# A change to a kernel

A Trainium2 kernel in raw Bass for eight cores. Each change is traced through the code before it is run; then its result is given, and at the end why.

## The inputs

The reference program's inputs, by name, type and shape, before any split over the cores:

~~~text
L0_attn_x: float32 [8, 2048, 1024]
L0_attn_time_decay: float32 [64]
L0_attn_time_first: float32 [64]
L0_attn_key_w: float32 [64, 1024]
L0_attn_value_w: float32 [64, 1024]
L0_attn_output_w: float32 [1024, 64]
L0_attn_time_shift_gates: float32 [1024]
L0_attn_ln_w: float32 [1024]
L0_attn_ln_b: float32 [1024]
L0_ffn_W1: float32 [4096, 1024]
L0_ffn_b1: float32 [4096]
L0_ffn_W2: float32 [1024, 4096]
L0_ffn_b2: float32 [1024]
L1_attn_W_x: float32 [2048, 1024]
L1_attn_b_x: float32 [2048]
L1_attn_W_dt: float32 [1024, 1024]
L1_attn_b_dt: float32 [1024]
L1_attn_A_log: float32 [1024]
L1_ffn_weight: float32 [1024, 1024]
~~~

## The kernel

This version passes the check below. Parts that the changes do not touch are left out, as marked.

~~~python
import contextlib
import numpy as np
import ml_dtypes
import concourse.bass as bass
import concourse.mybir as mybir
from concourse.bass_utils import run_bass_kernel_spmd
F32 = mybir.dt.float32
BF16 = mybir.dt.bfloat16
FP8 = mybir.dt.float8e4
I32 = mybir.dt.int32
Alu = mybir.AluOpType
Act = mybir.ActivationFunctionType
AxX = mybir.AxisListType.X
NPBF = ml_dtypes.bfloat16
M23 = 1.5 * 2.0 ** 23
FMAX = float((2 - 2.0 ** -23) * 2.0 ** 127)
P_MIN = float((2 - 2.0 ** -23) * 2.0)
E_LO = float(np.expm1(0.001))
E_HI = float(np.expm1(1.0))
T5 = float(np.float32(np.tanh(5.0)))
B, S, D, N, FF = 8, 2048, 1024, 64, 4096
DC = D // 128
J = FF // 128
G = 4
GW = S // G
TT = GW // 128
class Chain:
    def __init__(self, sem):
        self.sem, self.n = sem, 0
    def __call__(self, ins):
        ins.then_inc(self.sem, 1)
        self.n += 1
        return self.n
def build_core():
    nc = bass.Bass("TRN2", target_bir_lowering=False)
    ins, outs = {}, {}
    def I(name, shape, dt=F32):
        ins[name] = nc.dram_tensor(name, shape, dt, kind="ExternalInput").ap()
        return ins[name]
# ... lines 40 to 51 left out
    xnsp = nc.dram_tensor("xnspill", [128, DC, GW], BF16, kind="Internal").ap()
    outs["outT"] = nc.dram_tensor("outT", [D, S], F32, kind="ExternalOutput").ap()
    outT = outs["outT"]
    with contextlib.ExitStack() as EX:
        E = EX.enter_context
        fence = E(nc.sbuf_tensor("fence", [128, 212800], mybir.dt.uint8))
        BASE = 16512
        ZU = 1024
        XB = ZU + 32 * 4096
        Y = XB + 4 * 8192
        YT = Y + 8192
        YX = YT + 9 * 2048
        CB = YX + 3 * 2048 + 2 * 2048 + 2048 + 4096 + 2048
        HOLE = ZU + 31 * 4096 + 3072
        def at(name, off, shape, dt):
            return nc.alloc_sbuf_tensor_at(name, shape, dt, offset=BASE + off)
        w1all = at("w1f", ZU, [128, J * 1024], F32)
# ... lines 69 to 73 left out
        X = [at("xslot%d" % g, XB + 8192 * g, [128, DC, GW], BF16) for g in range(G)]
        SOFF = (Y, Y + 4096, YT + 6 * 2048, XB, XB + 4096, YT, YT + 2 * 2048, YT + 4 * 2048)
        stg = [at("stage%d" % k, SOFF[k], [128, 1024], F32) for k in range(8)]
        L = {n: at("l1_" + n, YT + 2048 * i, [128, GW], F32) for i, n in
# ... lines 78 to 89 left out
        dump2 = at("absdump2", YX + 5 * 2048, [128, D], BF16)
# ... lines 91 to 97 left out
        AT = {n: at("at_" + n, YT + 2048 * i, [N, GW], F32) for i, n in
# ... lines 99 to 106 left out
        scl = at("scl", o + 2080, [128, 24], F32)
        absc = at("absc", o + 2176, [128, 80], F32)
# ... lines 109 to 122 left out
        WN = ("w1", "w2", "dt", "x", "f")
        wsum = {n: scl[:, i:i + 1] for i, n in enumerate(WN)}
        wscl = {n: scl[:, 8 + i:9 + i] for i, n in enumerate(WN)}
        wrec = {n: scl[:, 16 + i:17 + i] for i, n in enumerate(WN)}
        hcar, pcar, mcar = car[:, 0:8], car[:, 8:16], car[:, 16:24]
        ps = E(nc.psum_tensor("ps", [128, 4096], F32))
        def bank(b):
            return ps[:, 512 * b:512 * (b + 1)]
        def pair(b):
            return ps[:, 512 * b:512 * (b + 2)]
        def sem(name):
            return E(nc.semaphore(name))
        s_const, s_kvin, s_owin = sem("const_in"), sem("kv_in"), sem("ow_in")
        s_xin = [sem("x_in%d" % t) for t in range(16)]
        s_w1in = [sem("w1_in%d" % k) for k in range(8)]
        s_S = [sem("stage_in%d" % k) for k in range(8)]
        s_spill, s_xback = sem("xn_spilled"), sem("xn_back")
        s_xr, s_xst = [sem("xr_in%d" % k) for k in range(8)], [sem("x1_out%d" % k) for k in range(8)]
        s_acc = [sem("y_added%d" % k) for k in range(2)]
        s_a0, s_d0, s_su, s_ow = sem("act_setup"), sem("dve_setup"), sem("setup_mm"), sem("ow_cast")
        s_bn, s_rs, s_nm, s_xt = sem("ln1_stat"), sem("ln1_rstd"), sem("ln1_nmr"), sem("ln1_norm")
        s_tp, s_ev, s_eva = sem("ln1_tr"), sem("ln1_evac_dve"), sem("ln1_evac_act")
        s_mtp, s_mtd, s_xs, s_sq, s_kvm = sem("mix_half_pool"), sem("mix_half_dve"), sem("mix_made"), sem("mix_sq"), sem("kv_mm")
        s_am, s_dp, s_stb = sem("attn_act"), sem("attn_dve"), sem("states_bf")
        s_ab1, s_abs2, s_absa, s_absd = sem("abs_w1"), sem("abs_w2"), sem("abs_l1_act"), sem("abs_l1_dve")
        s_sum, s_scm, s_scd = sem("wsum"), sem("scale_mm"), sem("scale_ready")
        s_tw1, s_td1, s_tw, s_td = sem("w1_int"), sem("w1_tern"), sem("w_int"), sem("w_tern")
# ... lines 150 to 152 left out
        s_t1, s_n1, s_n2, s_amx = sem("ln2_tr"), sem("ln2_norm"), sem("ln2_norm_bf"), sem("ln2_amax")
        s_q1, s_q2, s_dg, s_rho = sem("q_round"), sem("q_bf"), sem("rho_diag"), sem("rho_mm")
        s_t2, s_t3, s_e2, s_e3, s_rrow = sem("xn1_tr"), sem("q_tr"), sem("xn1_evac"), sem("q_evac"), sem("rho_row")
        s_l1 = sem("l1_mm")
        s_z, s_bt, s_ct, s_E, s_dA = sem("z_out"), sem("b_out"), sem("c_out"), sem("e_held"), sem("dta")
        s_ez, s_ln, s_alp, s_tanh, s_gate = sem("exp_z"), sem("dt_made"), sem("alpha"), sem("tanh_c"), sem("gate")
        s_v, s_h, s_abv, s_abh, s_y = sem("v_made"), sem("h_scan"), sem("abs_v"), sem("abs_h"), sem("y_made")
        s_c = sem("dve_chain")
        dv = Chain(s_c)
        blk = E(nc.Block())
        KEEP = 6
        SLOT = {}
        for i in range(J):
            SLOT["a2", i] = (0, 1, 2, 5, 6, 7)[i % 6]
        for T in range(KEEP, J):
            SLOT["t2", T] = (3, 4, 2, 0, 1)[(T - KEEP) % 5]
        for i in range(32):
            SLOT["a1", i] = i % 3
        for b in range(3, 32):
            SLOT["t1", b] = 2 if b == 3 else b % 2
        LOADS = list(SLOT)
        CNT = {k: 16 * len([q for q in LOADS[:n + 1] if SLOT[q] == SLOT[k]]) for n, k in enumerate(LOADS)}
        PREV = {k: ([q for q in LOADS[:n] if SLOT[q] == SLOT[k]] or [None])[-1] for n, k in enumerate(LOADS)}
        def w2_block(T):
            return J - KEEP + T if T < KEEP else T - KEEP
        def l1_block(i):
            return i + 3 if i < 29 else i - 29
        def tern_src(T):
            if T < J:
                return ("a2", J - KEEP + T) if T < KEEP else ("t2", T)
            b = T - J
            return ("a1", 29 + b) if b < 3 else ("t1", b)
        def l1_kind(b):
            return ("dt", "x", "x", "f")[b % 4]
        def l1_col(b):
            c, w = b // 4, b % 4
            return 48 + (c, 8 + c, 16 + c, 24 + c)[w]
        def act_abs(i):
            return i % 4 == 3
        def n_abs(i, act):
            return len([q for q in range(i + 1) if act_abs(q) == act])
        def xk(i):
            return i if i < 8 else (i - 8) % 3
        def xrb(i):
            return xr[xk(i)] if xk(i) < 3 else L[("z", "bu", "v", "c0", "h")[i - 3]]
        def xr_cnt(i):
            return 16 * len([q for q in range(i + 1) if xk(q) == xk(i)])
        def sgb(i):
            return (sg[0], sg[1], L["ha"], L["c1"])[i % 4] if i < 8 else sg[i % 2]
        QS = (3, 0, 1, 2)
        @blk.sync
        def _(e):
            for dst, src in ((identb, c_identb), (identf, c_ident), (onesf, c_ones), (oned, c_oned)):
                e.dma_start(out=dst[:], in_=src).then_inc(s_const, 16)
            e.dma_start(out=vp[:, 0:98], in_=vpk).then_inc(s_const, 16)
            for t in range(16):
                e.dma_start(out=xt[t][:], in_=x_in[t * 128:(t + 1) * 128, :]).then_inc(s_xin[t], 16)
                if t == 7:
                    e.dma_start(out=kvs[:], in_=kvt).then_inc(s_kvin, 16)
                    e.dma_start(out=owf[:], in_=owt).then_inc(s_owin, 16)
            for i in range(8):
                if i >= 5:
                    e.wait_ge(s_xt, 4 * i - 17)
                e.dma_start(out=w1all[:, 4096 * i:4096 * (i + 1)], in_=w1p[:, i * 4096:(i + 1) * 4096]).then_inc(s_w1in[i], 16)
            for key in LOADS:
                kind, i = key
                k = SLOT[key]
                pk, q = PREV[key] or (None, 0)
                if pk is None:
                    if k < 2:
                        e.wait_ge(s_xt, 16)
                    elif k == 2:
                        e.wait_ge(s_ab1, 16)
                    elif k < 5:
                        e.wait_ge(s_f1, J)
                    else:
                        e.wait_ge(s_stb, G)
                elif pk == "a2":
                    if q >= J - KEEP:
                        e.wait_ge(s_td, q - (J - KEEP) + 1)
                    else:
                        e.wait_ge(s_abs2, q + 1)
                elif pk == "t2":
                    e.wait_ge(s_td, q + 1)
                elif pk == "a1":
                    if q >= 29:
                        e.wait_ge(s_td, J + q - 29 + 1)
                    elif act_abs(q):
                        e.wait_ge(s_absa, n_abs(q, True))
                    else:
                        e.wait_ge(s_absd, n_abs(q, False))
                else:
                    e.wait_ge(s_td, J + q + 1)
                if kind == "a2":
                    src = w2p[:, i * 1024:(i + 1) * 1024]
                elif kind == "t2":
                    src = w2p[:, w2_block(i) * 1024:(w2_block(i) + 1) * 1024]
                elif kind == "a1":
                    src = l1p[:, l1_block(i) * 1024:(l1_block(i) + 1) * 1024]
                else:
                    src = l1p[:, i * 1024:(i + 1) * 1024]
                e.dma_start(out=stg[k][:], in_=src).then_inc(s_S[k], 16)
        @blk.tensor
        def _(e):
            e.wait_ge(s_const, 80)
            for t in range(16):
                if t >= 2:
                    if t % 2 == 0:
                        e.wait_ge(s_ev, t // 2)
                    else:
                        e.wait_ge(s_eva, t // 2)
# ... lines 264 to 300 left out
            def scale(b, cols, k):
                e.matmul(ps[:, 512 * b:512 * b + cols.shape[1]], onesf[:], cols, start=True, stop=True)._wait_ge(s_sum, k + 1).then_inc(s_scm, 1)
            scale(3, wsum["w1"], 0)
            def ffn1(g, p):
                q = g * J + p
                if g == 0:
                    e.wait_ge(s_td1, p + 1)
                if p >= 3:
                    e.wait_ge(s_gelu, q - 2)
                b = p % 3
                for c in range(DC):
                    m = e.matmul(bank(b), w1q[p][:, c * 128:(c + 1) * 128], X[g][:, c, :], start=(c == 0), stop=(c == DC - 1))
                m.then_inc(s_f1, 1)
            def ffn2(g, c):
                b = 4 + c % 2
                if c >= 2:
                    e.wait_ge(s_silu, g * DC + c - 1)
                else:
                    e.wait_ge(s_gelu, (g + 1) * J)
                for j in range(J):
                    m = e.matmul(bank(b), w2q[j][:, c * 128:(c + 1) * 128], hq[j][:], start=(j == 0), stop=(j == J - 1))
                m.then_inc(s_f2, 1)
            def omm(g, c, b):
                i = g * DC + c
                e.wait_ge(s_silu, i + 1)
                if c >= 2 and g:
                    e.wait_ge(s_t, i - 1)
                e.matmul(bank(b), owb[:, c * 128:(c + 1) * 128], states[:, g * GW:(g + 1) * GW], start=True, stop=True).then_inc(s_o, 1)
# ... lines 329 to 357 left out
            def tr_norm(g, tt):
                if tt:
                    e.wait_ge(s_n2, 4 * g + tt)
                else:
                    e.wait_ge(s_bn2, 4 * g + 4)
                for c in range(DC):
                    m = e.matmul(ps[:, 2048 + 128 * c:2048 + 128 * (c + 1)], X[g][:, c, tt * 128:(tt + 1) * 128], identb[:],
                                 start=True, stop=True)
                m.then_inc(s_t1, 1)
            def tr_back(g, tt, q):
# ... lines 368 to 371 left out
                src = qt if q else xn1t
                e.wait_ge(s_q2 if q else s_n2, 4 * g + tt + 1)
                for c in range(DC):
                    m = e.matmul(ps[:, 3072 + 128 * c:3072 + 128 * (c + 1)], src[:, c * 128:(c + 1) * 128], identb[:],
                                 start=True, stop=True)
                m.then_inc(s_t3 if q else s_t2, 1)
                if q:
                    e.matmul(ps[:, 1536 + 128 * tt:1536 + 128 * (tt + 1)], onesf[:], diag[:], start=True, stop=True)._wait_ge(
                        s_dg, 4 * g + tt + 1).then_inc(s_rho, 1)
            def ln2_at(g, p):
                if 4 <= p < 8:
                    tr_stat(g, p - 4)
                if p >= 10 and (p - 10) % 4 == 0 and (p - 10) // 4 < TT:
                    tr_norm(g, (p - 10) // 4)
                if p >= 13 and (p - 13) % 4 == 0 and (p - 13) // 4 < TT:
                    tr_back(g, (p - 13) // 4, False)
                if p >= 16 and p % 4 == 0 and (p - 16) // 4 < TT:
                    tr_back(g, (p - 16) // 4, True)
            e.wait_ge(s_scd, 1)
            for p in range(J):
                ffn1(0, p)
            scale(3, wsum["w2"], 1)
            e.wait_ge(s_scd, 2)
            for T in range(J):
                e.wait_ge(s_td, T + 1)
                if T == 0:
                    e.wait_ge(s_gelu, J)
                j = w2_block(T)
                for c in range(DC):
                    m = e.matmul(bank(c), w2q[j][:, c * 128:(c + 1) * 128], hq[j][:], start=(T == 0), stop=(T == J - 1))
                    if T == J - 1:
                        m.then_inc(s_f2, 1)
            e.wait_ge(s_stb, G)
            e.wait_ge(s_ow, 1)
            for c in range(4):
                omm(0, c, c)
            for g in range(1, G):
                for p in range(J):
                    ln2_at(g - 1, p)
                    if g == 1 and p < 3:
                        e.wait_ge(s_t, p + 1)
                    if g == 3 and p == 0:
                        e.wait_ge(s_xback, 16)
                    if g > 1 and p == 0:
                        e.wait_ge(s_gate, (g - 1) * DC)
                    ffn1(g, p)
                    if g == 1 and p < 2:
                        omm(0, 4 + 2 * p, 4 + 2 * p)
                        omm(0, 5 + 2 * p, 5 + 2 * p)
                if g == 1:
                    e.wait_ge(s_n2, 4)
                    scale(4, scl[:, 2:5], 2)
                    e.wait_ge(s_scd, 3)
                e.wait_ge(s_e3, 4 * g)
                e.wait_ge(s_rrow, g)
                e.wait_ge(s_gelu, (g + 1) * J)
                for c in range(DC):
                    if c >= 2:
                        omm(g, c - 2, 6 + c % 2)
                    l1(g - 1, c)
                    ffn2(g, c)
                omm(g, 6, 6)
# ... lines 434 to 441 left out
        def _(e):
# ... lines 443 to 446 left out
            def evac(t):
                b = 4 + 2 * (t % 2)
                g, tt = t // TT, t % TT
                e.tensor_copy(X[g][:, :, tt * 128:(tt + 1) * 128], pair(b).rearrange("p (c t) -> p c t", t=128))._wait_ge(
                    s_tp, t + 1).then_inc(s_ev, 1)
            def stat(t):
                k = t % 4
                if t >= 4:
                    e.wait_ge(s_bn, t - 3)
                e.bn_stats(bst[:, 12 * k:12 * k + 6], xt[t][:, 0:512])._wait_ge(s_xin[t], 16)
                n = dv(e.bn_stats(bst[:, 12 * k + 6:12 * k + 12], xt[t][:, 512:1024]))
                if t >= 4:
                    e.wait_ge(s_xt, t - 3)
                e.bn_aggr(mv[:, 2 * k:2 * k + 2], bst[:, 12 * k:12 * k + 12])._wait_ge(s_c, n).then_inc(s_bn, 1)
            def nmr(q):
                kk = 2 * (q % 2)
                e.wait_ge(s_bn, 2 * q + 2)
                for u in range(2):
                    m = e.scalar_tensor_tensor(rs4[:, 4 + kk + u:5 + kk + u], mv[:, 2 * (kk + u):2 * (kk + u) + 1], -1.0,
                                               rs4[:, kk + u:kk + u + 1], Alu.mult, Alu.mult)._wait_ge(s_rs, 2 * q + 2)
                m.then_inc(s_nm, 1)
            def setup_a():
                e.tensor_scalar(gsig1m, gsig, 1.0, -1.0, Alu.subtract, Alu.mult)._wait_ge(s_a0, 1)
                n = dv(e.scalar_tensor_tensor(aneg, alog, 0.0, atmp, Alu.max, Alu.add)._wait_ge(s_a0, 4))
                e.tensor_scalar(aneg, aneg, -1.0, None, Alu.mult)._wait_ge(s_c, n)
# ... lines 472 to 480 left out
            def setup_b():
                e.wait_ge(s_su, 2)
                e.wait_ge(s_d0, 1)
                for c in range(DC):
                    for h in range(2):
                        m = e.scalar_tensor_tensor(kvp[:, h * 512 + c * N:h * 512 + (c + 1) * N], ps[:, h * N:(h + 1) * N], -1.0 / D,
                                                   kvs[:, h * 512 + c * N:h * 512 + (c + 1) * N], Alu.mult, Alu.add)
                m.then_inc(s_d0, 1)
# ... lines 489 to 503 left out
            def mix_a(n):
                a, c = n // DC, n % DC
                if n == 1:
                    e.wait_ge(s_ev, 8)
                    e.wait_ge(s_eva, 8)
                else:
                    e.wait_ge(s_xs, n - 1)
                e.tensor_scalar(mixt[1][:], X[(a + 2) % G][:, c, :], gsig[:, c:c + 1], None, Alu.mult).then_inc(s_mtd, 1)
            def mix_b(n):
                a, c = n // DC, n % DC
                if n >= 2:
                    e.wait_ge(s_kvm, n - 1)
                e.scalar_tensor_tensor(xs[n % 2][:], X[a][:, c, :], gsig1m[:, c:c + 1], mixt[n % 2][:], Alu.mult, Alu.add)._wait_ge(
                    s_mtd if n % 2 else s_mtp, n // 2 + 1).then_inc(s_xs, 1)
            def post(a, st):
# ... lines 519 to 530 left out
                elif st == 2:
                    e.wait_ge(s_c, dv.n)
                    e.scalar_tensor_tensor(AT["kv"][:], AT["vr"][:], bvv, AT["kr"][:], Alu.add, Alu.mult)._wait_ge(
                        s_am, 4 * a + 4).then_inc(s_dp, 1)
                    if a:
                        e.wait_ge(s_stb, a)
                        n = dv(e.tensor_copy(stc, AT["st"][:, GW - 1:GW]))
                        e.wait_ge(s_c, n)
                    e.tensor_tensor_scan(AT["st"][:], wv.broadcast_to([N, GW]), AT["kv"][:], stc if a else 0.0, Alu.mult, Alu.add)._wait_ge(
                        s_dp, 4 * a + 3).then_inc(s_dp, 1)
            for n in range(32):
# ... lines 542 to 545 left out
                if a and c in (1, 3, 5):
                    post(a - 1, (c - 1) // 2)
            def scale(n, k, src, numel, eps, op1):
                m = dv(e.tensor_reduce(wsum[n], src, AxX, Alu.add))
                e.wait_ge(s_c, m)
                e.nop().then_inc(s_sum, 1)
                return lambda b: scale2(n, k, b, numel, eps, op1)
            def scale2(n, k, b, numel, eps, op1):
                m = dv(e.tensor_scalar(wscl[n], ps[:, 512 * b:512 * b + 1], 1.0 / numel, eps, Alu.mult, op1)._wait_ge(s_scm, k + 1))
                e.reciprocal(wrec[n], wscl[n])._wait_ge(s_c, m).then_inc(s_scd, 1)
            e.wait_ge(s_ab1, 16)
            scale("w1", 0, absc[:, 0:16], D * FF, 1e-8, Alu.max)(3)
            def clip1(p):
                if p:
                    e.wait_ge(s_td1, p)
                e.tensor_scalar(w1q[p][:], w1f[p].bitcast(I32), 1.0, -1.0, Alu.min, Alu.max, saturate=False)._wait_ge(
                    s_tw1, p + 1).then_inc(s_td1, 1)
            def clip(T):
                dst = w2q[w2_block(T)] if T < J else l1q[T - J]
                e.tensor_scalar(dst[:], stg[SLOT[tern_src(T)]].bitcast(I32)[:], 1.0, -1.0, Alu.min, Alu.max, saturate=False)._wait_ge(
                    s_tw, T + 1).then_inc(s_td, 1)
            def absw(col, key, s):
                e.tensor_reduce(absc[:, col:col + 1], stg[SLOT[key]][:], AxX, Alu.add, apply_absolute_value=True)._wait_ge(
                    s_S[SLOT[key]], CNT[key]).then_inc(s, 1)
            for p in range(J):
                clip1(p)
                if p < 3:
                    post(G - 1, p)
                absw(16 + p, ("a2", p), s_abs2)
            e.wait_ge(s_abs2, 32)
            scale("w2", 1, absc[:, 16:48], D * FF, 1e-8, Alu.max)(3)
            for T in range(32):
                clip(T)
            def ep(g, c, b):
                i = g * DC + c
                e.wait_ge(s_o, i + 1)
                e.tensor_mul(sgb(i)[:], bank(b), sgb(i)[:])._wait_ge(s_silu, i + 1).then_inc(s_t, 1)
                e.wait_ge(s_xr[xk(i)], xr_cnt(i))
                e.tensor_add(xrb(i)[:], sgb(i)[:], xrb(i)[:])._wait_ge(s_t, i + 1).then_inc(s_x1, 1)
            def l1_evac(g, c):
                k = g * DC + c
                cb = cbuf[k % 2]
                if k:
                    e.wait_ge(s_alp, k)
                e.wait_ge(s_rrow, g + 1)
                e.scalar_tensor_tensor(L["z"][:], bank(0), wscl["dt"], rrow[:], Alu.mult, Alu.mult)._wait_ge(s_l1, 4 * k + 1).then_inc(s_z, 1)
                e.scalar_tensor_tensor(L["bu"][:], bank(1), wscl["x"], rrow[:], Alu.mult, Alu.mult)._wait_ge(s_l1, 4 * k + 2).then_inc(s_bt, 1)
                n = dv(e.tensor_scalar(L["bu"][:], L["bu"][:], bx[:, c:c + 1], 5.0, Alu.add, Alu.min)._wait_ge(s_bt, k + 1))
                if k >= 2:
                    e.wait_ge(s_acc[k % 2], 16 * (k // 2))
                e.scalar_tensor_tensor(cb[:], bank(2), wscl["x"], rrow[:], Alu.mult, Alu.mult)._wait_ge(s_l1, 4 * k + 3).then_inc(s_ct, 1)
                e.tensor_scalar(L["z"][:], L["z"][:], E_LO, E_HI, Alu.max, Alu.min)._wait_ge(s_ez, k + 1).then_inc(s_E, 1)
                return n
            def l1_rec_a(g, c, n):
                k = g * DC + c
                e.tensor_scalar(L["al"][:], L["z"][:], aneg[:, c:c + 1], -10.0, Alu.mult, Alu.max)._wait_ge(s_ln, k + 1).then_inc(s_dA, 1)
                e.wait_ge(s_c, n)
                return dv(e.scalar_tensor_tensor(L["bu"][:], L["bu"][:], -5.0, L["z"][:], Alu.max, Alu.mult))
            def l1_rec_b(g, c, n):
                k = g * DC + c
                e.wait_ge(s_c, n)
                e.tensor_mul(L["v"][:], L["al"][:], L["bu"][:])._wait_ge(s_alp, k + 1).then_inc(s_v, 1)
                if k:
                    e.wait_ge(s_y, k)
                e.tensor_tensor_scan(L["h"][:], L["al"][:], L["v"][:], hcar[:, c:c + 1] if g else 0.0, Alu.mult, Alu.add)._wait_ge(
                    s_v, k + 1).then_inc(s_h, 1)
                return dv(e.tensor_tensor_scan(L["al"][:], L["al"][:], zero.broadcast_to([128, GW]),
                                               pcar[:, c:c + 1] if g else FMAX, Alu.mult, Alu.add))
            def l1_tail(g, c, n):
                k = g * DC + c
                cb = cbuf[k % 2]
                e.wait_ge(s_abv, k + 1)
                m = dv(e.scalar_tensor_tensor(L["ha"][:], L["ha"][:], P_MIN, L["v"][:], Alu.max, Alu.max)._wait_ge(s_abh, k + 1))
                e.wait_ge(s_c, m)
                m = dv(e.tensor_tensor_scan(L["ha"][:], L["al"][:], L["ha"][:], mcar[:, c:c + 1] if g else 1.0, Alu.mult, Alu.is_ge))
                if g < G - 1:
                    e.wait_ge(s_h, k + 1)
                    e.tensor_copy(hcar[:, c:c + 1], L["h"][:, GW - 1:GW])
                    e.tensor_copy(pcar[:, c:c + 1], L["al"][:, GW - 1:GW])
                e.wait_ge(s_c, m)
                m2 = dv(e.scalar_tensor_tensor(cb[:], cb[:], T5, L["ha"][:], Alu.min, Alu.mult)._wait_ge(s_tanh, k + 1))
                if g < G - 1:
                    e.tensor_copy(mcar[:, c:c + 1], L["ha"][:, GW - 1:GW])
                e.wait_ge(s_h, k + 1)
                m2 = dv(e.scalar_tensor_tensor(cb[:], cb[:], -T5, L["h"][:], Alu.max, Alu.mult)._wait_ge(s_c, m2))
                e.wait_ge(s_c, m2)
                e.tensor_mul(cb[:], cb[:], L["gt"][:])._wait_ge(s_gate, k + 1).then_inc(s_y, 1)
            def stat2(g, tt):
                b = 4 + 2 * (tt % 2)
                e.bn_stats(bst[:, 12 * tt:12 * tt + 6], bank(b))._wait_ge(s_t1s, 4 * g + tt + 1)
                n = dv(e.bn_stats(bst[:, 12 * tt + 6:12 * tt + 12], bank(b + 1)))
                if g:
                    e.wait_ge(s_n2, 4 * g)
                e.bn_aggr(mv[:, 2 * tt:2 * tt + 2], bst[:, 12 * tt:12 * tt + 12])._wait_ge(s_c, n).then_inc(s_bn2, 1)
            def nmr2(g):
                e.wait_ge(s_bn2, 4 * g + 4)
                e.wait_ge(s_rs2, 2 * g + 2)
                for tt in range(TT):
                    m = e.scalar_tensor_tensor(rs4[:, 4 + tt:5 + tt], mv[:, 2 * tt:2 * tt + 1], -1.0, rs4[:, tt:tt + 1], Alu.mult, Alu.mult)
                m.then_inc(s_nm2, 1)
            def amax2(g, tt):
                i = 4 * g + tt
                if i >= 4:
                    e.wait_ge(s_q1, i - 3)
                n = dv(e.tensor_reduce(amx[:, 4 * tt:4 * tt + 1], x1n[tt % 2][:], AxX, Alu.max, apply_absolute_value=True)._wait_ge(s_n1, i + 1))
                n = dv(e.tensor_scalar(amx[:, 4 * tt:4 * tt + 1], amx[:, 4 * tt:4 * tt + 1], 1e-5, None, Alu.max)._wait_ge(s_c, n))
                n = dv(e.reciprocal(amx[:, 4 * tt + 1:4 * tt + 2], amx[:, 4 * tt:4 * tt + 1])._wait_ge(s_c, n))
                m = dv(e.tensor_scalar(amx[:, 4 * tt + 2:4 * tt + 3], amx[:, 4 * tt:4 * tt + 1], 1.0 / 127.0, None, Alu.mult))
                e.tensor_scalar(amx[:, 4 * tt + 1:4 * tt + 2], amx[:, 4 * tt + 1:4 * tt + 2], 127.0, None, Alu.mult)._wait_ge(s_c, n).then_inc(s_amx, 1)
                if i:
                    e.wait_ge(s_rho, i)
                e.tensor_scalar(diag[:], identf[:], amx[:, 4 * tt + 2:4 * tt + 3], None, Alu.mult)._wait_ge(s_c, m).then_inc(s_dg, 1)
            def quant2(g, tt):
                i = 4 * g + tt
                if i:
                    e.wait_ge(s_t3, i)
                e.tensor_scalar(qt[:], x1n[tt % 2][:], M23, None, Alu.subtract)._wait_ge(s_q1, i + 1).then_inc(s_q2, 1)
            def ln2_at(g, p):
                if 4 <= p < 8:
                    stat2(g, p - 4)
                if p == 9:
                    nmr2(g)
                if p >= 10 and (p - 10) % 4 == 0 and (p - 10) // 4 < TT:
                    tt = (p - 10) // 4
                    if g and tt == 0:
                        e.wait_ge(s_y, g * DC)
                        e.wait_ge(s_acc[0], 16 * 4 * g)
                    amax2(g, tt)
                if p >= 13 and (p - 13) % 4 == 0 and (p - 13) // 4 < TT:
                    quant2(g, (p - 13) // 4)
            for c in range(DC):
                ep(0, c, c)
            rec_n = 0
            for g in range(1, G + 1):
                for p in range(J):
                    if g > 1:
                        if p == 0:
                            l1_tail(g - 2, DC - 1, rec_n)
                        if g <= G and p == 1:
                            ep(g - 1, 6, 6)
                        if g <= G and p == 2:
                            ep(g - 1, 7, 7)
                    if g == 1 and not act_abs(p):
                        absw(l1_col(l1_block(p)), ("a1", p), s_absd)
                    ln2_at(g - 1, p)
                if g == 1:
                    e.wait_ge(s_absa, 8)
                    e.wait_ge(s_absd, 24)
                    dv(e.tensor_reduce(wsum["dt"], absc[:, 48:56], AxX, Alu.add))
                    dv(e.tensor_reduce(wsum["x"], absc[:, 56:72], AxX, Alu.add))
                    m = dv(e.tensor_reduce(wsum["f"], absc[:, 72:80], AxX, Alu.add))
                    e.wait_ge(s_c, m)
                    e.nop().then_inc(s_sum, 1)
                    e.tensor_scalar(wscl["dt"], ps[:, 2048:2049], 1.0 / (D * D), 1e-5, Alu.mult, Alu.add)._wait_ge(s_scm, 3)
                    e.tensor_scalar(wscl["x"], ps[:, 2049:2050], 0.5 / (D * D), 1e-5, Alu.mult, Alu.add)
                    m = dv(e.tensor_scalar(wscl["f"], ps[:, 2050:2051], 1.0 / (D * D), 1e-5, Alu.mult, Alu.max))
                    e.reciprocal(scl[:, 18:21], scl[:, 10:13])._wait_ge(s_c, m).then_inc(s_scd, 1)
                    for b in range(4):
                        clip(32 + b)
                for s in range(DC):
                    n = l1_evac(g - 1, s)
                    if g == 1 and s < DC - 1:
                        for b in range(2):
                            clip(32 + 4 * (s + 1) + b)
                    if s:
                        l1_tail(g - 1, s - 1, rec_n)
                    n = l1_rec_a(g - 1, s, n)
                    if g < G and s >= 2:
                        ep(g, s - 2, 6 + s % 2)
                    rec_n = l1_rec_b(g - 1, s, n)
                    if g == 1 and s < DC - 1:
                        for b in range(2, 4):
                            clip(32 + 4 * (s + 1) + b)
            l1_tail(G - 1, DC - 1, rec_n)
        @blk.scalar
        def _(e):
            e.wait_ge(s_const, 80)
            e.activation(gsig, tsg, Act.Sigmoid).then_inc(s_a0, 1)
            e.activation(atmp, alog, Act.Abs).then_inc(s_a0, 1)
            e.activation(atmp, atmp, Act.Exp, scale=-1.0)._wait_ge(s_a0, 2).then_inc(s_a0, 1)
            e.activation(atmp, atmp, Act.Ln, bias=1.0)._wait_ge(s_a0, 3).then_inc(s_a0, 1)
            e.activation(wv, tdv, Act.Exp).then_inc(s_a0, 1)
            e.activation(etf, tfv, Act.Exp).then_inc(s_a0, 1)
            def abs1(i):
                if i == 0:
                    e.wait_ge(s_ow, 1)
                else:
                    e.wait_ge(s_ab1, i)
                e.activation(dump[:], w1all[:, 2048 * i:2048 * (i + 1)], Act.Abs, accum_out=absc[:, i:i + 1])._wait_ge(s_w1in[i // 2], 16).then_inc(s_ab1, 1)
            def evac(t):
                b = 4 + 2 * (t % 2)
                g, tt = t // TT, t % TT
                e.activation(X[g][:, :, tt * 128:(tt + 1) * 128], pair(b).rearrange("p (c t) -> p c t", t=128), Act.Copy)._wait_ge(
                    s_tp, t + 1).then_inc(s_eva, 1)
            for q in range(8):
# ... lines 741 to 743 left out
                e.activation(rs4[:, kk:kk + 2], vv[:, kk:kk + 2, 1], Act.Ln, bias=c_eps).then_inc(s_rs, 1)
                e.activation(rs4[:, kk:kk + 2], rs4[:, kk:kk + 2], Act.Exp, scale=-0.5)._wait_ge(s_rs, 2 * q + 1).then_inc(s_rs, 1)
                e.wait_ge(s_nm, q + 1)
                for u in range(2):
# ... lines 748 to 758 left out
            def post(a, st):
# ... lines 760 to 764 left out
                elif st == 1:
                    e.activation(AT["rs"][:], AT["rs"][:], Act.Ln, bias=c_eps[0:N, :])._wait_ge(s_dp, 4 * a + 1).then_inc(s_am, 1)
                    e.activation(AT["rs"][:], AT["rs"][:], Act.Exp, scale=-0.5)._wait_ge(s_am, 4 * a + 2).then_inc(s_am, 1)
                elif st == 2:
                    e.activation(AT["kr"][:], AT["kr"][:], Act.Exp, scale=netf, bias=ekb)._wait_ge(s_dp, 4 * a + 2).then_inc(s_am, 1)
                else:
                    e.activation(states[:, a * GW:(a + 1) * GW], AT["st"][:], Act.Copy)._wait_ge(s_dp, 4 * a + 4).then_inc(s_stb, 1)
            i1 = 6
            for n in range(32):
# ... lines 774 to 783 left out
                abs1(i1)
                i1 += 1
            post(G - 1, 0)
            def tern1(p):
                e.activation(w1f[p].bitcast(I32), w1f[p], Act.Copy, scale=wrec["w1"]).then_inc(s_tw1, 1)
            def tern(T):
                key = tern_src(T)
                k = SLOT[key]
                nm = "w2" if T < J else l1_kind(T - J)
                e.activation(stg[k].bitcast(I32)[:], stg[k][:], Act.Copy, scale=wrec[nm])._wait_ge(s_S[k], CNT[key]).then_inc(s_tw, 1)
            def gelu(g, p):
                q = g * J + p
                if g and p == 0:
                    e.wait_ge(s_f2, g * DC)
                e.activation(hq[p][:], bank(p % 3), Act.Gelu, bias=b1v[:, p:p + 1])._wait_ge(s_f1, q + 1).then_inc(s_gelu, 1)
            e.wait_ge(s_scd, 1)
            tern1(0)
            tern1(1)
            for p in range(J):
# ... lines 803 to 806 left out
                gelu(0, p)
            e.wait_ge(s_scd, 2)
            for T in range(32):
                tern(T)
            def silu(g, c, b):
                i = g * DC + c
                if i >= 8:
                    e.wait_ge(s_x1, i - 1)
                elif i >= 4:
                    e.wait_ge(s_x1, i - 3)
                e.activation(sgb(i)[:], bank(b), Act.Silu, bias=b2v[:, c:c + 1])._wait_ge(s_f2, i + 1).then_inc(s_silu, 1)
            def cast(g, c):
                i = g * DC + c
                e.activation(X[g][:, c, :], xrb(i)[:], Act.Copy)._wait_ge(s_x1, i + 1).then_inc(s_cast, 1)
            def absa(i):
                k, col = SLOT["a1", i], l1_col(l1_block(i))
                if i > 3:
                    e.wait_ge(s_absa, n_abs(i, True) - 1)
                e.activation(dump2[:], stg[k][:], Act.Abs, accum_out=absc[:, col:col + 1])._wait_ge(
                    s_S[k], CNT["a1", i]).then_inc(s_absa, 1)
            def rstd2(g):
                e.wait_ge(s_bn2, 4 * g + 4)
                vv = mv.rearrange("p (k two) -> p k two", two=2)
                e.activation(rs4[:, 0:4], vv[:, :, 1], Act.Ln, bias=c_eps).then_inc(s_rs2, 1)
                e.activation(rs4[:, 0:4], rs4[:, 0:4], Act.Exp, scale=-0.5)._wait_ge(s_rs2, 2 * g + 1).then_inc(s_rs2, 1)
            def norm2(g, tt):
                i = 4 * g + tt
                if tt == 0:
# ... lines 835 to 841 left out
                if i >= 2:
                    e.wait_ge(s_q2, i - 1)
                e.activation(x1n[tt % 2][:], pair(4), Act.Identity, scale=rs4[:, tt:tt + 1], bias=rs4[:, 4 + tt:5 + tt])._wait_ge(
                    s_t1, i + 1).then_inc(s_n1, 1)
                if i:
                    e.wait_ge(s_t2, i)
                e.activation(xn1t[:], pair(4), Act.Identity, scale=rs4[:, tt:tt + 1], bias=rs4[:, 4 + tt:5 + tt]).then_inc(s_n2, 1)
            def qround(g, tt):
                i = 4 * g + tt
                e.activation(x1n[tt % 2][:], x1n[tt % 2][:], Act.Identity, scale=amx[:, 4 * tt + 1:4 * tt + 2], bias=c_m23)._wait_ge(
                    s_amx, i + 1).then_inc(s_q1, 1)
            def back(g, tt, q):
                i = 4 * g + tt
                dst = X[QS[g]] if q else X[g]
                if q and tt == 0 and g == 0:
                    e.wait_ge(s_spill, 16)
                e.activation(dst[:, :, tt * 128:(tt + 1) * 128], pair(6).rearrange("p (c t) -> p c t", t=128), Act.Copy)._wait_ge(
                    s_t3 if q else s_t2, i + 1).then_inc(s_e3 if q else s_e2, 1)
            def rho_out(g):
                if g == 0:
                    e.wait_ge(s_absa, 8)
                e.activation(rrow[:], bank(3), Act.Copy)._wait_ge(s_rho, 4 * g + 4).then_inc(s_rrow, 1)
            def ln2_at(g, p):
                if p == 8:
                    rstd2(g)
                if p >= 9 and (p - 9) % 4 == 0 and (p - 9) // 4 < TT:
                    norm2(g, (p - 9) // 4)
                if p >= 11 and (p - 11) % 4 == 0 and (p - 11) // 4 < TT:
                    qround(g, (p - 11) // 4)
                if p >= 12 and (p - 12) % 4 == 0 and (p - 12) // 4 < TT:
                    back(g, (p - 12) // 4, False)
                if p >= 15 and (p - 15) % 4 == 0 and (p - 15) // 4 < TT:
                    back(g, (p - 15) // 4, True)
# ... lines 875 to 880 left out
            for g in range(1, G + 1):
                for p in range(J):
                    if g > 1 and p == 1:
                        cast(g - 1, 5)
                    if g > 1 and p == 2:
                        cast(g - 1, 6)
                    if g > 1 and p == 3:
                        cast(g - 1, 7)
                    if g < G:
                        gelu(g, p)
                    if g == 1 and act_abs(p):
                        absa(p)
                    ln2_at(g - 1, p)
                rho_out(g - 1)
                if g == 1:
                    e.wait_ge(s_scd, 3)
                    for b in range(4):
                        tern(32 + b)
                for s in range(DC):
                    k = (g - 1) * DC + s
                    if g < G and s >= 1:
                        silu(g, s - 1, 4 + (s - 1) % 2)
                    e.activation(L["z"][:], L["z"][:], Act.Exp, bias=bdt[:, s:s + 1])._wait_ge(s_z, k + 1).then_inc(s_ez, 1)
                    if g == 1 and s < DC - 1:
                        for b in range(2):
                            tern(32 + 4 * (s + 1) + b)
                    e.activation(L["z"][:], L["z"][:], Act.Ln, bias=1.0)._wait_ge(s_E, k + 1).then_inc(s_ln, 1)
                    e.activation(L["al"][:], L["al"][:], Act.Exp)._wait_ge(s_dA, k + 1).then_inc(s_alp, 1)
                    if g == 1 and s < DC - 1:
                        for b in range(2, 4):
                            tern(32 + 4 * (s + 1) + b)
                    e.activation(cbuf[k % 2][:], cbuf[k % 2][:], Act.Tanh, bias=bx[:, 8 + s:9 + s])._wait_ge(s_ct, k + 1).then_inc(s_tanh, 1)
                    if k:
                        e.wait_ge(s_y, k)
                    e.activation(L["gt"][:], bank(3), Act.Silu, scale=wscl["f"])._wait_ge(s_l1, 4 * k + 4).then_inc(s_gate, 1)
                    e.activation(L["ha"][:], L["h"][:], Act.Abs)._wait_ge(s_h, k + 1).then_inc(s_abh, 1)
                    e.activation(L["v"][:], L["v"][:], Act.Abs).then_inc(s_abv, 1)
                    if g < G and s >= 3:
                        cast(g, s - 3)
                if g < G:
                    silu(g, 7, 5)
        @blk.gpsimd
        def _(e):
            def mix_a(n):
                a, c = n // DC, n % DC
                if n >= 2:
                    e.wait_ge(s_xs, n - 1)
                e.tensor_scalar(mixt[0][:], X[(a + 2) % G][:, c, :], gsig[:, c:c + 1], None, Alu.mult).then_inc(s_mtp, 1)
            def xload(i):
                if i >= G * DC:
# ... lines 931 to 937 left out
            def xstore(i):
                g, c = i // DC, i % DC
                e.dma_start(out=outT[c * 128:(c + 1) * 128, g * GW:(g + 1) * GW], in_=xrb(i)[:])._wait_ge(s_x1, i + 1).then_inc(s_xst[xk(i)], 16)
            def add(k):
                g, c = k // DC, k % DC
                e.wait_ge(s_xst[xk(k)], xr_cnt(k))
                e.dma_start(out=outT[c * 128:(c + 1) * 128, g * GW:(g + 1) * GW], in_=cbuf[k % 2][:], accum_op=Alu.add)._wait_ge(
                    s_y, k + 1).then_inc(s_acc[k % 2], 16)
            e.wait_ge(s_a0, 1)
# ... lines 947 to 952 left out
            e.wait_ge(s_kvm, 32)
            e.wait_ge(s_stb, G)
            for i in range(3):
                xload(i)
# ... lines 957 to 987 left out
    def A(n):
        return np.asarray(inputs[n], f32)
    def blocks(w):
        o, i = w.shape
        return w.reshape(o // 128, 128, i // 128, 128).transpose(3, 0, 2, 1)
# ... lines 993 to 1019 left out
def kernel(**inputs):
    in_maps = _host_layout(inputs)
    nc, ins, outs = build_core()
    res = run_bass_kernel_spmd(nc, in_maps, core_ids=list(range(B)))
    out = np.stack([np.asarray(r["outT"]).T for r in res.results], axis=0)
    return np.ascontiguousarray(out, dtype=np.float32)
~~~

## The check

Each version is built for the chip and then run in the instruction-level simulator with its race detector on. The run must end, and the outputs must be finite and agree with the reference within bounds. A version can fail by a data race, a semaphore race, a deadlock, NaN or inf, wrong values, a read of memory that it has not written, or a refusal by the build. The simulator fills memory that was never written with NaN and refuses most reads of bytes that still belong to an earlier tile.

## Change 1, to the kernel above

~~~diff
--- before.py
+++ after.py
@@ -11,6 +11,7 @@
 Alu = mybir.AluOpType
 Act = mybir.ActivationFunctionType
 AxX = mybir.AxisListType.X
+AxXY = mybir.AxisListType.XY
 NPBF = ml_dtypes.bfloat16
 M23 = 1.5 * 2.0 ** 23
 FMAX = float((2 - 2.0 ** -23) * 2.0 ** 127)
@@ -135,7 +136,7 @@
         s_const, s_kvin, s_owin = sem("const_in"), sem("kv_in"), sem("ow_in")
         s_xin = [sem("x_in%d" % t) for t in range(16)]
         s_w1in = [sem("w1_in%d" % k) for k in range(8)]
-        s_S = [sem("stage_in%d" % k) for k in range(8)]
+        s_S = [sem("stage_in%d" % k) for k in range(16)]
         s_spill, s_xback = sem("xn_spilled"), sem("xn_back")
         s_xr, s_xst = [sem("xr_in%d" % k) for k in range(8)], [sem("x1_out%d" % k) for k in range(8)]
         s_acc = [sem("y_added%d" % k) for k in range(2)]
@@ -160,28 +161,36 @@
         s_c = sem("dve_chain")
         dv = Chain(s_c)
         blk = E(nc.Block())
-        KEEP = 6
+        KEEP, KEEP1 = 6, 10
         SLOT = {}
         for i in range(J):
             SLOT["a2", i] = (0, 1, 2, 5, 6, 7)[i % 6]
         for T in range(KEEP, J):
             SLOT["t2", T] = (3, 4, 2, 0, 1)[(T - KEEP) % 5]
-        for i in range(32):
-            SLOT["a1", i] = i % 3
-        for b in range(3, 32):
-            SLOT["t1", b] = 2 if b == 3 else b % 2
+        for i in range(32 - KEEP1):
+            SLOT["a1", i] = (8, 9, 10, 11, 12, 13, 14, 15, 0, 1, 2)[i % 11]
+        for b in range(KEEP1):
+            SLOT["a1", 32 - KEEP1 + b] = b if b < 3 else 6 + b
+        for b in range(KEEP1, 32):
+            SLOT["t1", b] = (0, 1, 14, 15)[(b - KEEP1) % 4] if b < 24 else b % 2
         LOADS = list(SLOT)
         CNT = {k: 16 * len([q for q in LOADS[:n + 1] if SLOT[q] == SLOT[k]]) for n, k in enumerate(LOADS)}
         PREV = {k: ([q for q in LOADS[:n] if SLOT[q] == SLOT[k]] or [None])[-1] for n, k in enumerate(LOADS)}
+        def stage(k):
+            if k < 8:
+                return stg[k][:]
+            return w1all[:].rearrange("p (u c) -> p u c", c=1024)[:, 4 * (k - 8):4 * (k - 7), 512:768]
+        def like(ap, k):
+            return ap if k < 8 else ap.rearrange("p (a b) -> p a b", b=256)
         def w2_block(T):
             return J - KEEP + T if T < KEEP else T - KEEP
         def l1_block(i):
-            return i + 3 if i < 29 else i - 29
+            return i + KEEP1 if i < 32 - KEEP1 else i - (32 - KEEP1)
         def tern_src(T):
             if T < J:
                 return ("a2", J - KEEP + T) if T < KEEP else ("t2", T)
             b = T - J
-            return ("a1", 29 + b) if b < 3 else ("t1", b)
+            return ("a1", 32 - KEEP1 + b) if b < KEEP1 else ("t1", b)
         def l1_kind(b):
             return ("dt", "x", "x", "f")[b % 4]
         def l1_col(b):
@@ -189,6 +198,11 @@
             return 48 + (c, 8 + c, 16 + c, 24 + c)[w]
         def act_abs(i):
             return i % 4 == 3
+        def abs_at(p):
+            return range(p, p + 1) if p < 4 else range(min(32, 4 + (3 * (p - 4)) // 2), min(32, 4 + (3 * (p - 3)) // 2))
+        SCALE_P, EARLY = 26, 5
+        def tern_at(s, half):
+            return range(EARLY + 4 * s + 2 * half, min(32, EARLY + 4 * s + 2 * half + 2))
         def n_abs(i, act):
             return len([q for q in range(i + 1) if act_abs(q) == act])
         def xk(i):
@@ -225,8 +239,10 @@
                         e.wait_ge(s_ab1, 16)
                     elif k < 5:
                         e.wait_ge(s_f1, J)
+                    elif k < 8:
+                        e.wait_ge(s_stb, G)
                     else:
-                        e.wait_ge(s_stb, G)
+                        e.wait_ge(s_td1, 4 * (k - 7))
                 elif pk == "a2":
                     if q >= J - KEEP:
                         e.wait_ge(s_td, q - (J - KEEP) + 1)
@@ -235,8 +251,8 @@
                 elif pk == "t2":
                     e.wait_ge(s_td, q + 1)
                 elif pk == "a1":
-                    if q >= 29:
-                        e.wait_ge(s_td, J + q - 29 + 1)
+                    if q >= 32 - KEEP1:
+                        e.wait_ge(s_td, J + q - (32 - KEEP1) + 1)
                     elif act_abs(q):
                         e.wait_ge(s_absa, n_abs(q, True))
                     else:
@@ -251,7 +267,7 @@
                     src = l1p[:, l1_block(i) * 1024:(l1_block(i) + 1) * 1024]
                 else:
                     src = l1p[:, i * 1024:(i + 1) * 1024]
-                e.dma_start(out=stg[k][:], in_=src).then_inc(s_S[k], 16)
+                e.dma_start(out=stage(k), in_=like(src, k)).then_inc(s_S[k], 16)
         @blk.tensor
         def _(e):
             e.wait_ge(s_const, 80)
@@ -415,13 +431,12 @@
                     if g > 1 and p == 0:
                         e.wait_ge(s_gate, (g - 1) * DC)
                     ffn1(g, p)
+                    if g == 1 and p == SCALE_P:
+                        e.wait_ge(s_n2, 4)
+                        scale(4, scl[:, 2:5], 2)
                     if g == 1 and p < 2:
                         omm(0, 4 + 2 * p, 4 + 2 * p)
                         omm(0, 5 + 2 * p, 5 + 2 * p)
-                if g == 1:
-                    e.wait_ge(s_n2, 4)
-                    scale(4, scl[:, 2:5], 2)
-                    e.wait_ge(s_scd, 3)
                 e.wait_ge(s_e3, 4 * g)
                 e.wait_ge(s_rrow, g)
                 e.wait_ge(s_gelu, (g + 1) * J)
@@ -562,10 +577,13 @@
                     s_tw1, p + 1).then_inc(s_td1, 1)
             def clip(T):
                 dst = w2q[w2_block(T)] if T < J else l1q[T - J]
-                e.tensor_scalar(dst[:], stg[SLOT[tern_src(T)]].bitcast(I32)[:], 1.0, -1.0, Alu.min, Alu.max, saturate=False)._wait_ge(
+                k = SLOT[tern_src(T)]
+                if T > J:
+                    e.wait_ge(s_td, T)
+                e.tensor_scalar(like(dst[:], k), stage(k).bitcast(I32), 1.0, -1.0, Alu.min, Alu.max, saturate=False)._wait_ge(
                     s_tw, T + 1).then_inc(s_td, 1)
             def absw(col, key, s):
-                e.tensor_reduce(absc[:, col:col + 1], stg[SLOT[key]][:], AxX, Alu.add, apply_absolute_value=True)._wait_ge(
+                e.tensor_reduce(absc[:, col:col + 1], stage(SLOT[key]), AxX if SLOT[key] < 8 else AxXY, Alu.add, apply_absolute_value=True)._wait_ge(
                     s_S[SLOT[key]], CNT[key]).then_inc(s, 1)
             for p in range(J):
                 clip1(p)
@@ -675,6 +693,18 @@
                     quant2(g, (p - 13) // 4)
             for c in range(DC):
                 ep(0, c, c)
+            def l1_scale():
+                e.wait_ge(s_absa, 8)
+                e.wait_ge(s_absd, 24)
+                dv(e.tensor_reduce(wsum["dt"], absc[:, 48:56], AxX, Alu.add))
+                dv(e.tensor_reduce(wsum["x"], absc[:, 56:72], AxX, Alu.add))
+                m = dv(e.tensor_reduce(wsum["f"], absc[:, 72:80], AxX, Alu.add))
+                e.wait_ge(s_c, m)
+                e.nop().then_inc(s_sum, 1)
+                e.tensor_scalar(wscl["dt"], ps[:, 2048:2049], 1.0 / (D * D), 1e-5, Alu.mult, Alu.add)._wait_ge(s_scm, 3)
+                e.tensor_scalar(wscl["x"], ps[:, 2049:2050], 0.5 / (D * D), 1e-5, Alu.mult, Alu.add)
+                m = dv(e.tensor_scalar(wscl["f"], ps[:, 2050:2051], 1.0 / (D * D), 1e-5, Alu.mult, Alu.max))
+                e.reciprocal(scl[:, 18:21], scl[:, 10:13])._wait_ge(s_c, m).then_inc(s_scd, 1)
             rec_n = 0
             for g in range(1, G + 1):
                 for p in range(J):
@@ -685,37 +715,29 @@
                             ep(g - 1, 6, 6)
                         if g <= G and p == 2:
                             ep(g - 1, 7, 7)
-                    if g == 1 and not act_abs(p):
-                        absw(l1_col(l1_block(p)), ("a1", p), s_absd)
+                    if g == 1:
+                        for i in abs_at(p):
+                            if not act_abs(i):
+                                absw(l1_col(l1_block(i)), ("a1", i), s_absd)
                     ln2_at(g - 1, p)
-                if g == 1:
-                    e.wait_ge(s_absa, 8)
-                    e.wait_ge(s_absd, 24)
-                    dv(e.tensor_reduce(wsum["dt"], absc[:, 48:56], AxX, Alu.add))
-                    dv(e.tensor_reduce(wsum["x"], absc[:, 56:72], AxX, Alu.add))
-                    m = dv(e.tensor_reduce(wsum["f"], absc[:, 72:80], AxX, Alu.add))
-                    e.wait_ge(s_c, m)
-                    e.nop().then_inc(s_sum, 1)
-                    e.tensor_scalar(wscl["dt"], ps[:, 2048:2049], 1.0 / (D * D), 1e-5, Alu.mult, Alu.add)._wait_ge(s_scm, 3)
-                    e.tensor_scalar(wscl["x"], ps[:, 2049:2050], 0.5 / (D * D), 1e-5, Alu.mult, Alu.add)
-                    m = dv(e.tensor_scalar(wscl["f"], ps[:, 2050:2051], 1.0 / (D * D), 1e-5, Alu.mult, Alu.max))
-                    e.reciprocal(scl[:, 18:21], scl[:, 10:13])._wait_ge(s_c, m).then_inc(s_scd, 1)
-                    for b in range(4):
-                        clip(32 + b)
+                    if g == 1 and p == SCALE_P:
+                        l1_scale()
+                    if g == 1 and p > SCALE_P:
+                        clip(32 + p - SCALE_P - 1)
                 for s in range(DC):
                     n = l1_evac(g - 1, s)
-                    if g == 1 and s < DC - 1:
-                        for b in range(2):
-                            clip(32 + 4 * (s + 1) + b)
+                    if g == 1:
+                        for b in tern_at(s, 0):
+                            clip(32 + b)
                     if s:
                         l1_tail(g - 1, s - 1, rec_n)
                     n = l1_rec_a(g - 1, s, n)
                     if g < G and s >= 2:
                         ep(g, s - 2, 6 + s % 2)
                     rec_n = l1_rec_b(g - 1, s, n)
-                    if g == 1 and s < DC - 1:
-                        for b in range(2, 4):
-                            clip(32 + 4 * (s + 1) + b)
+                    if g == 1:
+                        for b in tern_at(s, 1):
+                            clip(32 + b)
             l1_tail(G - 1, DC - 1, rec_n)
         @blk.scalar
         def _(e):
@@ -790,7 +812,7 @@
                 key = tern_src(T)
                 k = SLOT[key]
                 nm = "w2" if T < J else l1_kind(T - J)
-                e.activation(stg[k].bitcast(I32)[:], stg[k][:], Act.Copy, scale=wrec[nm])._wait_ge(s_S[k], CNT[key]).then_inc(s_tw, 1)
+                e.activation(stage(k).bitcast(I32), stage(k), Act.Copy, scale=wrec[nm])._wait_ge(s_S[k], CNT[key]).then_inc(s_tw, 1)
             def gelu(g, p):
                 q = g * J + p
                 if g and p == 0:
@@ -822,7 +844,7 @@
                 k, col = SLOT["a1", i], l1_col(l1_block(i))
                 if i > 3:
                     e.wait_ge(s_absa, n_abs(i, True) - 1)
-                e.activation(dump2[:], stg[k][:], Act.Abs, accum_out=absc[:, col:col + 1])._wait_ge(
+                e.activation(like(dump2[:], k), stage(k), Act.Abs, accum_out=absc[:, col:col + 1])._wait_ge(
                     s_S[k], CNT["a1", i]).then_inc(s_absa, 1)
             def rstd2(g):
                 e.wait_ge(s_bn2, 4 * g + 4)
@@ -888,27 +910,28 @@
                         cast(g - 1, 7)
                     if g < G:
                         gelu(g, p)
-                    if g == 1 and act_abs(p):
-                        absa(p)
+                    if g == 1:
+                        for i in abs_at(p):
+                            if act_abs(i):
+                                absa(i)
                     ln2_at(g - 1, p)
+                    if g == 1 and p > SCALE_P:
+                        e.wait_ge(s_scd, 3)
+                        tern(32 + p - SCALE_P - 1)
                 rho_out(g - 1)
-                if g == 1:
-                    e.wait_ge(s_scd, 3)
-                    for b in range(4):
-                        tern(32 + b)
                 for s in range(DC):
                     k = (g - 1) * DC + s
                     if g < G and s >= 1:
                         silu(g, s - 1, 4 + (s - 1) % 2)
                     e.activation(L["z"][:], L["z"][:], Act.Exp, bias=bdt[:, s:s + 1])._wait_ge(s_z, k + 1).then_inc(s_ez, 1)
-                    if g == 1 and s < DC - 1:
-                        for b in range(2):
-                            tern(32 + 4 * (s + 1) + b)
+                    if g == 1:
+                        for b in tern_at(s, 0):
+                            tern(32 + b)
                     e.activation(L["z"][:], L["z"][:], Act.Ln, bias=1.0)._wait_ge(s_E, k + 1).then_inc(s_ln, 1)
                     e.activation(L["al"][:], L["al"][:], Act.Exp)._wait_ge(s_dA, k + 1).then_inc(s_alp, 1)
-                    if g == 1 and s < DC - 1:
-                        for b in range(2, 4):
-                            tern(32 + 4 * (s + 1) + b)
+                    if g == 1:
+                        for b in tern_at(s, 1):
+                            tern(32 + b)
                     e.activation(cbuf[k % 2][:], cbuf[k % 2][:], Act.Tanh, bias=bx[:, 8 + s:9 + s])._wait_ge(s_ct, k + 1).then_inc(s_tanh, 1)
                     if k:
                         e.wait_ge(s_y, k)
~~~

### Trace

1. Hunks in order.
 - `AxXY` is added.
 - `s_S` grows from 8 to 16 semaphores.
 - `KEEP1 = 10` is added, with new `SLOT` maps for `a1` and `t1`, so slots 8 to 15 appear.
 - `stage(k)` views `w1all` columns 512:768 of four 1024-column units; `like` splits the partner operand as 4 x 256.
 - `l1_block`, `tern_src`, `abs_at`, `SCALE_P`, `EARLY` and `tern_at` are new or changed.
 - Sync: new first waits on `s_td1`, and new `a1` waits.
 - PE: `scale(4, ...)` moves to p = 26 of g = 1, and its `s_scd` wait goes.
 - DVE: `clip` gains a `s_td` wait, `absw` takes 3-D operands, `l1_scale` moves to p = 26, and clips start at p = 27.
 - ACT: `tern` and `absa` use `stage`; terns start at p = 27.

2. Bytes of slots 8 to 15. A `w1f` unit is 4096 bytes, and columns 512:768 are its bytes 2048:3072. Slot 8 covers units 0-3, slot 15 units 28-31. The placements of `w1q`, `w2q`, `hq` and `l1q` (lines 69-73) are left out. `HOLE = ZU + 31 * 4096 + 3072` and `ZU = 1024` fit a `w1q[p]` stored one quarter ahead of its unit. That leaves three 1024-byte quarters, and `l1q` at 2048:3072 is the tenant that would explain the new `T > J` wait. That placement is inferred; the following steps assume the tighter case, in which `l1q[b]` overlaps unit b of the stage slots.

3. First load into slot k. `e.wait_ge(s_td1, 4 * (k - 7))` gives 4 for slot 8 and 32 for slot 15. `clip1(p)` is the last printed reader of unit p's fp32 data, and slot 8 needs p = 0..3, which is four increments. No clip of those units is still reading.

4. `a1` slots. For i = 0..21, slots are 8..15, 0, 1, 2, then 8..15 again for i = 11..18, and 0, 1, 2 for 19..21. Kept i = 22..31 are b = 0..9 in slots 0, 1, 2, 9..15. Load 11 waits on abs 0 (`n_abs(0, False)` = 1). Load 22 (slot 0) follows i = 19, an ACT abs (`19 % 4 == 3`), so `s_absa` 5. Load 25 (slot 9) follows i = 12. Each reuse waits for its last reader, so only one load is in flight per semaphore, as the Trainium skill's DMA page advises.

5. `t1` slots. b = 10 uses slot 0 after b = 0: `s_td` 33. b = 12 uses slot 14 after i = 30 (b = 8): 32 + 30 - 22 + 1 = 41. b = 13 waits for 42. b = 14 follows `t1` 10: 43. b = 20 is the last in slot 14, b = 21 the last in slot 15; b = 22..31 use slots 0 and 1. b = 24 in slot 0 follows b = 22. No wait names a clip at or after its own block.

6. Do the `l1q` writes hit a live stage? Clips 0..3 write units 0-3, slot 8, last read by i = 11 on ACT; `e.wait_ge(s_absa, 8)` in `l1_scale` precedes them on DVE. Clip 4 writes unit 4, in slot 9, which held b = 3; `e.wait_ge(s_td, T)` with T = 36 says clip 3 is finished, and clip 3 had waited on its tern. Clip 8 touches slot 10 (b = 4). Clip 24 touches slot 14, last used by b = 20; clip 28 touches slot 15, last used by b = 21. Terns ahead of a clip work in higher units or in slots 0-2. Closed.

7. Operands. `stage(k)` is [128, 4, 256] with steps inside a partition, as the partition rule requires. The DMA source, `dump2` and the clip output are split likewise. `AxXY` reduces both free dims into one column. The ACT accumulator adds along the free dims. All are SBUF operands from partition 0. The bitcast keeps 4-byte elements.

8. Abs schedule. `abs_at`: p = 4 gives 4, p = 5 gives 5 and 6, p = 7 gives 8 and 9, p = 17 gives 23 and 24, p = 22 gives 31, later p nothing. All 32 occur once, with 8 on ACT and 24 on DVE, before p = 26. `tern_at`: s = 0 gives 5, 6 then 7, 8; s = 6 gives 29, 30 then 31; s = 7 gives an empty range. With `EARLY` blocks 0..4 at p = 27..31, each block is done once on both engines, in the same order. Block 4c+3 is clipped before iteration c needs it: 7 is clipped at s = 0. The wait inside `l1` is left out.

9. Is there a cycle around p = 26? DVE reaches `l1_scale` after `quant2` of tt = 3 at p = 25, which needs PE's `tr_back` at p = 24 and ACT's `qround` at p = 23. PE then blocks at p = 26 on `s_sum` 3, which DVE supplies. ACT may meanwhile wait at gelu 27 for PE. DVE's `s_scm` 3 comes from that PE matmul. ACT at p = 27 waits in `back` tt = 3 for `s_t3` 4, from PE p = 28; PE needs only gelu 24 for p = 27 and nothing from DVE clips. Then ACT passes `s_scd` 3 and runs `tern(32)`, and DVE's `clip(32)` follows. SP's next `t1` load waits on clip 0 only after all `a1` loads are issued. No cycle in the printed lines.

10. Bank 4. At p = 26 `scale(4, ...)` writes columns 2048:2051. The last `tr_norm` is at p = 22, and its reader `norm2` ends with `s_n2` 4, which PE awaits. The DVE reads must then finish before `ffn2(1, 0)` writes bank 4, and PE's own `s_scd` wait is gone. `ffn2` for c = 0 waits on `s_gelu` 64, and gelu 28..31 follow ACT's `e.wait_ge(s_scd, 3)` at p = 27. The `s_scd` increment follows the chained reads. The order holds through ACT. `omm(1, ...)` uses banks 6 and 7.

11. Slots 0-2 against other tenants. Slot 2 lies over `YT + 6 * 2048`; its last block, b = 2, is clipped at p = 29, before `l1_evac(0, 0)`. Slots 0 and 1 stay in use until s = 6, as far as before. `rho_out(0)` still waits for `s_absa` 8 before `rrow`. `scl` and `wrec` reach ACT through `s_scd` 3, and the sums in `scl[:, 2:5]` reach PE through `s_sum` 3.

12. Semaphores: the visible ones total about 125 with the new eight, plus three hidden lines, out of the 256 on the core, of which some are reserved.

13. Weighing. No fault was found. The riskiest access is a clip's `l1q` write into units that also carry stage slots; `e.wait_ge(s_td, T)` closes it with the slot arithmetic of step 6. The removed PE wait is covered by `s_gelu`. The residual doubt is the hidden placement of the third quarter. The forecast is a pass.

Verdict before the run: it passes the check (chance of passing: 80 in 100).

### Result

The version passed the check. It also gave the right result on a Trainium2 chip.

## Why change 1 passed

A near version failed with a data race:

~~~text
RaceCondition: Single-core race (core 0)
WRITE(l1q4_144) without proper synchronization with prior op READ(w1f_43) which is DVE instruction #382, but this WRITE is only synchronized with DVE instructions through #378.
Prior Instruction I-5586 : DVE TensorScalarPtr wait:S[w_int]>=36 out=[dt.float8e4@l1q3_143_set:[[1024, 128], [1, 1024]]] in=[dt.int32@w1f_43_set+4608:[[32768, 128], [1024, 4], [1, 256]], 1, -1] op0=AluOpType.min reverse0=False op1=AluOpType.max reverse1=False apply_transpose=False is_tensor_scalar_addr=False is_scalar_tensor_tensor=False is_tensor_tensor_scan=False negate_second_output=False  update:S[w_tern]++1
[cut]
~~~

From that version to this one:

~~~diff
--- before.py
+++ after.py
@@ -579,4 +579,6 @@
                 dst = w2q[w2_block(T)] if T < J else l1q[T - J]
                 k = SLOT[tern_src(T)]
+                if T > J:
+                    e.wait_ge(s_td, T)
                 e.tensor_scalar(like(dst[:], k), stage(k).bitcast(I32), 1.0, -1.0, Alu.min, Alu.max, saturate=False)._wait_ge(
                     s_tw, T + 1).then_inc(s_td, 1)
~~~

The place most easily broken is the pair of neighbouring clips for blocks 3 and 4. `KEEP1` and the slot map put block 3 in slot 9, so `clip(35)` reads `w1all` units 4 to 7, columns 512:768. The message shows this: `w1f_43_set+4608` is 4 * 1024 + 512, with the read's step `[1024, 4]` and `wait:S[w_int]>=36`. `clip(36)` writes `l1q[4]`, and the detector reports that WRITE(l1q4_144) against the READ(w1f_43). The two clips come at p = 30 and p = 31, with nothing of `ln2_at` between them at p = 31.

The near version lacked only `if T > J:` / `e.wait_ge(s_td, T)`. There the write was synchronized with DVE instructions through #378 only, while the reader is #382. Both are on DVE, so the message shows that the detector does not count issue order on this engine as order between a read and a later overlapping write.

With the wait, `clip(36)` needs `s_td` at 36. Those are the increments of T = 0 to 35, so `clip(35)` has finished. `clip(32)` has no such wait; units 0 to 3 hold slot 8, last read by abs 11 on ACT, and `e.wait_ge(s_absa, 8)` in `l1_scale` covers it.

The trace in hindsight. The forecast was right. Step 6 decided it: "Clip 4 writes unit 4, in slot 9, which held b = 3", with `s_td` at 36. It is the very pair that the near version's message names. Step 2 and step 6 rested on a guess at the left-out placement of `l1q`. The message settles that `l1q[4]` overlaps the staged bytes of slot 9; that the other blocks follow the same layout is likely. The pass and the chip run settle the order step 8 left open inside `l1` only for these runs.

To carry over. When staging slots are laid over bytes that later outputs of the same engine will fill, find for each output write the last reader of those bytes, and check for a semaphore wait on that reader even when it is the instruction just before on the same queue.
